# A change to a kernel

A Trainium2 kernel in raw Bass. Each change is traced through the code before it is run; then its result is given, and at the end why.

## The inputs

From the reference program:

~~~python
kernel_name = 'mk_vit_tower_d1_tok_img768_r4_67b490'
~~~

The reference program's inputs, by name, type and shape:

~~~text
x: float32 [64, 3, 128, 128]
L0_tok_conv_w: float32 [192, 3, 16, 16]
L0_tok_conv_b: float32 [192]
L0_tok_wq: float32 [192, 192]
L0_tok_bq: float32 [192]
L0_tok_wk: float32 [192, 192]
L0_tok_bk: float32 [192]
L0_tok_wv: float32 [192, 192]
L0_tok_bv: float32 [192]
L0_tok_wo: float32 [192, 192]
L0_tok_bo: float32 [192]
L0_attn_ln_gamma: float32 [192]
L0_attn_ln_beta: float32 [192]
L0_attn_uv_W: float32 [192, 896]
L0_attn_uv_b: float32 [896]
L0_attn_gamma_qk: float32 [2, 128]
L0_attn_beta_qk: float32 [2, 128]
L0_attn_w_rel: float32 [255]
L0_attn_o_W: float32 [384, 192]
L0_attn_o_b: float32 [192]
L0_ffn_Wr: float32 [8, 192]
L0_ffn_W1: float32 [8, 768, 192]
L0_ffn_b1: float32 [8, 768]
L0_ffn_W2: float32 [8, 192, 768]
L0_ffn_b2: float32 [8, 192]
L0_ffn_sW1: float32 [768, 192]
L0_ffn_sb1: float32 [768]
L0_ffn_sW2: float32 [192, 768]
L0_ffn_sb2: float32 [192]
~~~

## The kernel

This version passes the check below. Parts that the changes do not touch are left out, as marked.

~~~python
import math
from contextlib import ExitStack
import concourse.bass as bass
from concourse import mybir
F32 = mybir.dt.float32
F32R = mybir.dt.float32r
I32 = mybir.dt.int32
U32 = mybir.dt.uint32
ALU = mybir.AluOpType
ACT = mybir.ActivationFunctionType
AX = mybir.AxisListType
P = 128
# ... lines 13 to 18 left out
GT = 512
G = T // GT
# ... lines 21 to 39 left out
HT, HS = GT // 2, SUB // 2
# ... lines 41 to 44 left out
HALVES = 2 * G
HP = HK // 2
# ... lines 47 to 63 left out
def least(eng, sem, n):
    if not isinstance(n, int) or n > 0:
# ... lines 66 to 105 left out
def tower(nc, d, scope, psum):
# ... lines 107 to 189 left out
    out_rows = after_conv("out_rows", [P, 2, HS, EMB])
# ... lines 191 to 241 left out
    def ys_bank(m):
        return (0, 1)[m % 2] if m < HS * MIXED else (0, 1, 5)[m % 3]
# ... lines 244 to 282 left out
    ys_done, h2_plus, shared_ready, out_stored = sem("ys_done"), sem("h2_plus"), sem("shared_ready"), sem("out_stored")
# ... lines 284 to 351 left out
    def _(sp):
# ... lines 353 to 399 left out
        def load_h2(h):
            g, half = h // 2, h % 2
            sp.wait_ge(h2_kept, 16 * g + 16)
            least(sp, out_stored, 16 * (h - 1))
            sp.dma_start(out_rows[:, half], d["h2"][g, :, HS * half:HS * half + HS, :]).then_inc(h2_loaded[half], 16)
        def store(h):
            sp.wait_ge(shared_ready, HS * h + HS)
            sp.dma_start(d["out"][HT * h:HT * h + HT, :].rearrange("(s p) e -> p s e", p=P), out_rows[:, h % 2]).then_inc(out_stored, 16)
# ... lines 408 to 431 left out
        for h in range(HALVES):
            if h + 1 < HALVES:
# ... lines 434 to 440 left out
            else:
                load_h2(h)
                if h < HALVES - 1:
# ... lines 444 to 452 left out
        store(HALVES - 2)
        store(HALVES - 1)
# ... lines 455 to 461 left out
        sp.wait_ge(out_stored, 16 * HALVES)
    @block.gpsimd
    def _(pool):
# ... lines 465 to 476 left out
        def coef1(g):
            pool.wait_ge(var1_ready, g + 1)
            if not isinstance(g, int) or g > 0:
# ... lines 480 to 516 left out
        def both(g):
            add_b_gau(g - 1)
            coef1(g)
            coef2_of(g - 1)
            rope_second(g)
        def front(g):
            coef1(g)
            rope_second(g)
        def load_w2(experts):
            for e in experts:
                pool.dma_start(w2[:, e], d["w2"][:, e]).then_inc(w2_in, 16)
        def put_gates(part, k):
            a, b = PARTS[part]
            pool.tensor_copy(x3_all[:, a:b, EMB], gate[:, k, a:b]).then_inc(gate_set, 1)
        def send(part, k, gates):
            pool.wait_ge(gate_set, gates)
            for t in range(*PARTS[part]):
                pool.indirect_dma_start(out=d["slot_rows"], out_offset=bass.IndirectOffsetOnAxis(ap=rows[:, k, t:t + 1], axis=0),
                                        in_=x3_all[:, t, :], in_offset=None).then_inc(sent[part][k], 16)
        def all_sent(part, k):
            a, b = PARTS[part]
            pool.wait_ge(sent[part][k], 16 * (b - a))
        pool.wait_ge(weights_in, ALL_WEIGHTS)
        steady(pool, front, both)
        pool.wait_ge(chunk_done, KP * G)
        for n, (tile, value) in enumerate(((ones[:], 1.0), (x3_in[TAIL:REST, 1, :], 0.0), (x3_in[TAIL:TAIL + 1, 1, :], 1.0),
                                           (x3_in[REST - 1:REST, 1, :], 1.0))):
            pool.memset(tile, value).then_inc(ones_ready, 1)
            pool.wait_ge(ones_ready, n + 1)
        both(G - 1)
        pool.wait_ge(pads_in, 16 * (G + 2))
        pool.wait_ge(x3_kept, 16 * (G - 2))
        pool.wait_ge(rows_ready, 1)
        pool.wait_ge(gates_ready, 1)
        put_gates(0, 0)
        put_gates(1, 0)
        send(0, 0, 2)
        add_b_gau(G - 1)
        coef2_of(G - 1)
        send(1, 0, 2)
        all_sent(0, 0)
        put_gates(0, 1)
        send(0, 1, 3)
        all_sent(1, 0)
        put_gates(1, 1)
        send(1, 1, 4)
        pool.wait_ge(x3_kept, 16 * G)
        pool.wait_ge(rows_ready, 2)
        pool.wait_ge(gates_ready, 2)
        put_gates(2, 0)
        send(2, 0, 5)
        all_sent(0, 1)
        load_w2(range(0, 2))
        all_sent(2, 0)
        put_gates(2, 1)
        send(2, 1, 6)
        all_sent(1, 1)
        load_w2(range(2, 4))
        all_sent(2, 1)
# ... lines 576 to 582 stand in the diff
            pool.tensor_copy(meta[:, bass.ds(s, 1)].rearrange("p a j w -> p (a j) w"), x_slot[:, par, :, EMB:ROW]).then_inc(meta_ready, 1)
# ... lines 584 to 589 stand in the diff
                pool.tensor_copy(tokens[:, j:j + 1], meta[:, bass.ds(s, 1), j, 1]).then_inc(tokens_ready, 1)
                pool.wait_ge(tokens_ready, 2 * s + j + 1)
                pool.wait_ge(y_ready, 2 * s + j + 1)
                apart(pool, pool_passed)
                pool.indirect_dma_start(out=d["out"], out_offset=bass.IndirectOffsetOnAxis(ap=tokens[:, j:j + 1], axis=0),
                                        in_=y_slot[:, j, 1, :], in_offset=None, compute_op=ALU.add).then_inc(added, 16)
        take_meta(0, 0, 0)
        add_rows(0, 0, 0)
        slots(pool, add_rows)
        pool.wait_ge(added, 32 * SLOTS)
    @block.scalar
    def _(act):
        def round_patches(g, chunks=(0, KP)):
            least(act, patches_in, 16 * g)
            for c in range(*chunks):
                if isinstance(g, int) and g == 0:
                    act.wait_ge(first_patches_in[c // 2], 16)
                least(act, chunk_done, KP * g + c - RING + 1)
                act.activation(patch_hi[:, c % RING, :], patches[:, c, :], ACT.Copy).then_inc(patches_rounded, 1)
        def conv_out(g, j):
            if j == 0:
                act.wait_ge(conv_done, g + 1)
            else:
                act.wait_ge(chunk_done, KP * g + KP)
            least(act, v_done, 2 * g)
            for part in ([tok.hi[:]] if j == 0 else [tok.both[0:TAIL], tok.rest[0:TAIL]]):
                n = part.shape[0]
                act.activation(part, psum[0:n, j, :], ACT.Identity, bias=b_conv[0:n, j:j + 1]).then_inc(tok_hi, 1)
        def q_a_out(g):
            least(act, scores_done, SUB * g)
            act.wait_ge(qk_done, 3 * g + 1)
            for h in range(2):
                act.activation(q_a[:, :, h, :], images(psum[:, 2, :]), ACT.Copy, scale=head_mask[:, h:h + 1]).then_inc(qk_by_act, 1)
        def k_out(g):
            act.wait_ge(qk_done, 3 * g + 2)
            for a in range(2):
                act.activation(k_b[32 * a:32 * a + 32, a, :], psum[64 + 32 * a:96 + 32 * a, 3, :], ACT.Copy).then_inc(qk_by_act, 1)
            act.wait_ge(qk_done, 3 * g + 3)
            for a in range(2):
                act.activation(k_a[32 * a:32 * a + 32, a, :], psum[32 * a:32 * a + 32, 4, :], ACT.Copy).then_inc(qk_by_act, 1)
        def v_out(g, half):
            least(act, pv_done, SUB * g)
            act.wait_ge(v_done, 2 * g + half + 1)
            for i in range(2):
                act.activation(v_dest(half, i), v_src(half, i), ACT.Copy).then_inc(v_ready, 1)
        def exp(g, s):
            act.wait_ge(shifted, SUB * g + s + 1)
            x = probs[:, s % 2, :, :, :]
            act.activation(x, x, ACT.Exp).then_inc(exp_done, 1)
        def probs_t_out(g, s):
            act.wait_ge(probs_turned, SUB * g + s + 1)
            least(act, pv_done, SUB * g + s - 1)
            act.activation(probs_t[:, s % 2, 0:3, :], psum[:, score_banks(s), 0:384], ACT.Copy).then_inc(probs_t_act, 1)
        def att_t_out(g, s):
            act.wait_ge(att_turned, SUB * g + s + 1)
            least(act, proj_done, SUB * g + s - 1)
            act.activation(att_t[0:HC, s % 2, :, :].rearrange("p h (i q) -> p i h q", i=2),
                           psum[0:HC, 5, 0:2 * P].rearrange("p (i h q) -> p i h q", i=2, h=2), ACT.Copy)\
               .then_inc(att_t_ready, 1)
# ... lines 649 to 788 left out
        def hs_hi_out(h, pairs=range(HP)):
            least(act, ys_done, HS * h)
# ... lines 791 to 811 left out
        def last(g):
# ... lines 813 to 883 left out
            for h in range(MIXED, HALVES - 1):
# ... lines 885 to 888 left out
                if h in W1_SPLITS:
                    w1_hi_out(2 + W1_SPLITS.index(h))
        act.wait_ge(patch_weights_in, 32)
        act.activation(w_conv_hi[:], w_conv_raw, ACT.Copy).then_inc(w_conv_rounded, 1)
        round_patches(0)
        act.wait_ge(const_ready, N_CONST)
        act.wait_ge(qkv_in, 48)
        round_weights(act, w_qkv, qkv_raw, qkv_hi)
        act.wait_ge(rows_set, 3)
        for t in (tok, xn_t):
            act.activation(t.rest[TAIL:REST], biased[TAIL:REST].rearrange("p s n -> p (s n)"), ACT.Copy).then_inc(rows_copied, 1)
        conv_out(0, 0)
        conv_out(0, 1)
        act.wait_ge(weights_in, ALL_WEIGHTS)
        q_a_out(0)
        k_out(0)
        v_out(0, 0)
        v_out(0, 1)
        exp(0, 0)
        exp(0, 1)
        probs_t_out(0, 0)
        probs_t_out(0, 1)
        steady(act, front, both)
        last(G - 1)
        def x_t_out(s):
            act.wait_ge(x_turned, s + 1)
            least(act, h_done, HK // 2 * s)
            act.activation(xs_t.hi[:], psum[:, RANKS, 0:SLOT], ACT.Copy).then_inc(x_t_hi, 1)
            for part in (xs_t.both[0:TAIL], xs_t.rest[0:TAIL]):
                act.activation(part, psum[0:TAIL, RANKS, SLOT:2 * SLOT], ACT.Copy).then_inc(x_t_hi, 1)
        def h_out(s, par, b):
            least(act, y_done, 2 * s - 2)
            act.wait_ge(h_done, HK // 2 * s + b + 1)
            act.activation(h_t[par][:, 2 * b:2 * b + 2, :].rearrange("p c t -> p (c t)"), h_pair(b), ACT.Relu).then_inc(h_by_act, 1)
        def y_out(s):
            act.wait_ge(meta_ready, s + 1)
            least(act, added, 32 * s)
            for j in range(2):
                act.wait_ge(y_plain_ready, 2 * s + j + 1)
                act.activation(y_slot[:, j, 1, :], y_slot[:, j, 0, :], ACT.Copy, scale=meta[:, bass.ds(s, 1), j, 0]).then_inc(y_ready, 1)
        def w1_out(s):
            e = act.value_load(slot_expert[0:1, bass.ds(s, 1)], min_val=0, max_val=NE - 1)
            least(act, h_done, HK // 2 * s)
            for now, i in ((ws1.hi, 0), (ws1.both, 2)):
                act.activation(now[:], w1[:, bass.ds(4 * HID * e + HID * i, HID)], ACT.Copy).then_inc(w1_by_act, 1)
        def step(s, par, half):
            h_out(s, par, 0)
            w1_out(s + 1)
            x_t_out(s + 1)
            h_out(s, par, 2)
            y_out(s - 1)
        act.wait_ge(hs_done, HP * HALVES)
        act.wait_ge(table_ready, 1)
        w1_out(0)
        x_t_out(0)
        hs_hi_out(HALVES - 1)
        act.wait_ge(w1_lo, 2 * NE)
        h_out(0, 0, 0)
# ... lines 947 to 953 stand in the diff
    def _(pe):
        def mm(out, lhs, rhs, start, stop):
            return pe.matmul(out, lhs, rhs, start=start, stop=stop)
        def conv(g, chunks=(0, KP)):
            if chunks[0] == 0:
                least(pe, probs_t_act, SUB * g)
                least(pe, probs_t_dve, SUB * g)
            for c in range(*chunks):
                pe.wait_ge(patches_split, KP * g + c + 1)
                for j in range(2):
                    w_hi, w_lo = w_conv_hi[:, c, cut(j)], w_conv_lo[:, c, cut(j)]
                    x_hi, x_lo = patch_hi[:, c % RING, :], patch_lo[:, c % RING, :]
                    for i, (w, x) in enumerate(((w_hi, x_hi), (w_lo, x_hi), (w_hi, x_lo))):
                        m = mm(psum[0:(TAIL if j else P), j, :], w, x, c == 0 and i == 0, c == KP - 1 and i == 2)
                    if j == 0 and c == KP - 1:
                        m.then_inc(conv_done, 1)
                m.then_inc(chunk_done, 1)
        def two(out, lhs, rhs):
            mm(out, lhs(HC + 1, 0), rhs(HC + 1, 0), True, False)
            return mm(out, lhs(HC, 1), rhs(HC, 1), False, True)
        def qk(g, m):
            pe.wait_ge(tok_hi, 3 * g + 3)
            pe.wait_ge(tok_lo, 2 * g + 2)
            if m < 2:
                least(pe, probs_t_act, SUB * g - 1)
                least(pe, probs_t_dve, SUB * g - 1)
            else:
                least(pe, att_ready, 2 * SUB * g)
            product(pe, psum[:, 2 + m, :], w_qkv.weights(slice(P * m, P * m + P)), tok.activations(slice(0, GT))).then_inc(qk_done, 1)
        def v(g, half):
            for s in range(2):
                t = P * (2 * half + s)
                m = product(pe, psum[:, half, EMB * s:EMB * s + EMB], tok.activations(slice(t, t + P)),
                            w_qkv.weights(slice(2 * EMB, 3 * EMB)))
            m.then_inc(v_done, 1)
        def scores(g, s):
            pe.wait_ge(qk_by_act, 6 * g + 6)
            pe.wait_ge(qk_by_dve, 4 * g + 4)
            if s == 1:
                pe.wait_ge(v_ready, 4 * g + 4)
            if s >= 2:
                pe.wait_ge(probs_t_act, SUB * g + s - 1)
                pe.wait_ge(probs_t_dve, SUB * g + s - 1)
            for i in range(2):
                t = slice(P * s + L * i, P * s + L * i + L)
                out = psum[:, score_banks(s) + i, :]
                mm(out[:, 0:4 * L], q_a[:, 2 * s + i].rearrange("p h q -> p (h q)"), k_a[:, :, t], True, True)
                m = mm(out[:, 4 * L:6 * L], q_b[:, 2 * s + i].rearrange("p h q -> p (h q)"), k_b[:, :, t], True, True)
            m.then_inc(scores_done, 1)
        def turn_probs(g, s):
            pe.wait_ge(exp_done, SUB * g + s + 1)
            for a in range(PAIRS):
                out = psum[:, score_banks(s) + a // 3, P * (a % 3):P * (a % 3) + P]
                m = pe.transpose(out, probs[:, s % 2, a].rearrange("p i k -> p (i k)"), ident)
            m.then_inc(probs_turned, 1)
        def pv(g, s):
            pe.wait_ge(probs_t_act, SUB * g + s + 1)
            pe.wait_ge(probs_t_dve, SUB * g + s + 1)
# ... lines 1012 to 1028 left out
        def turn_xn(g, j):
            pe.wait_ge(xn_ready, SUB * g + SUB)
            if j == 0:
                least(pe, gated_ready, EC * g)
            else:
                least(pe, h2_ready, 2 * g - 1)
            if j:
                apart(pe, pe_passed)
            for s in range(SUB):
                m = pe.transpose(psum[0:(TAIL if j else P), 6 + j, P * s:P * s + P], xn[:, s, cut(j)], ident)
            m.then_inc(xn_turned, 1)
# ... lines 1040 to 1099 left out
        def front(g):
# ... lines 1101 to 1119 left out
            turn_xn(g, 0)
            turn_xn(g, 1)
# ... lines 1122 to 1138 left out
        def both(g):
# ... lines 1140 to 1168 left out
            turn_xn(g, 0)
            turn_xn(g, 1)
# ... lines 1171 to 1190 left out
        def hs(h, pairs=range(HP)):
            if h == 0 and 0 in pairs:
                pe.wait_ge(shared_hi, 3)
                pe.wait_ge(shared_lo, 2)
                pe.wait_ge(one_rows_copied, 1)
                pe.wait_ge(probs_t_act, SUB * G - 1)
                pe.wait_ge(probs_t_dve, SUB * G - 1)
            if h == MIXED:
                pe.wait_ge(h2_ready, 2 * G)
            pe.wait_ge(x_hi, 3 * h + 3)
            pe.wait_ge(x_lo, 2 * h + 2)
            for b in pairs:
                n = HP * h + b
                least(pe, hs_lo_ready, before(hs_bank, n))
                for i in range(2):
                    c = 2 * b + i
                    m = product(pe, psum[:, hs_bank(n), HT * i:HT * i + HT], ws1.weights(slice(P * c, P * c + P)), xs_t.activations(slice(0, HT)))
                m.then_inc(hs_done, 1)
        def ys(h, subtiles=range(HS)):
            if h == 0 and 0 in subtiles:
                pe.wait_ge(shared_hi, 4)
                pe.wait_ge(shared_lo, 3)
                pe.wait_ge(probs_t_act, SUB * G)
                pe.wait_ge(probs_t_dve, SUB * G)
            for s in subtiles:
                m = HS * h + s
                least(pe, shared_ready, before(ys_bank, m))
                if first_use(ys_bank, m) and ys_bank(m) == 5:
                    pe.wait_ge(logits_read, G)
                for c in range(HK):
                    if c % 2 == 0:
                        pe.wait_ge(hs_lo_ready, HP * h + c // 2 + 1)
                    for i, (h_part, w_part) in enumerate(((hs_hi, ws2_hi), (hs_hi, ws2_lo), (hs_lo, ws2_hi))):
                        mul = pe.matmul(psum[:, ys_bank(m), 0:EMB], h_part[:, c, P * s:P * s + P], w_part[:, c, :],
                                        start=(c == 0 and i == 0), stop=(c == HK - 1 and i == 2))
                mul.then_inc(ys_done, 1)
        def rank(batch):
            a, b = BATCHES[batch]
            pe.wait_ge(mask_ready, batch + 1)
            pe.wait_ge(ones_ready, 1)
            pe.wait_ge(att_ready, 2 * SUB * G)
            n = (b - a) * NE
            chosen_of = mask[:].rearrange("p t e -> p (t e)")[:, 0:n]
            pe.matmul(psum[:, RANKS, 0:n], tri, chosen_of, start=True, stop=True)
            pe.matmul(psum[:, RANKS, n:2 * n], ones[:], chosen_of, start=True, stop=True).then_inc(ranks_done, 1)
        def last(g):
            b = g - 1
            turn_att(g, 0)
            uv(b, 5)
            scores(g, 3)
            proj(g, 0)
            gqk(b)
            turn_att(g, 1)
            uv(b, 6)
            proj(g, 1)
            turn_probs(g, 2)
            uv(b, 7)
            pv(g, 2)
            turn_probs(g, 3)
            uv(b, 8)
            turn_att(g, 2)
            hs(0, (0,))
            kv(b, 0)
            pv(g, 3)
            proj(g, 2)
            hs(0, (1,))
            kv(b, 1)
            turn_att(g, 3)
            kv(b, 2)
# ... lines 1260 to 1272 stand in the diff
            ys(1, (1,))
            turn_x3(b, 0, SUB * g + SUB)
            uv(g, 2)
            turn_x3(b, 1, 0)
            hs(2, (0,))
            uv(g, 3)
            hs(2, (1,))
            uv(g, 4)
            route(b, (0, 1))
            route(b, (2, 3))
            hs(2, (2,))
            uv(g, 5)
            ys(2, (0,))
            gqk(g)
            ys(2, (1,))
            uv(g, 6)
            hs(3, (0,))
            uv(g, 7)
            hs(3, (1,))
            uv(g, 8)
            hs(3, (2,))
            kv(g, 0)
            ys(3, (0,))
            kv(g, 1)
            ys(3, (1,))
            kv(g, 2)
            hs(4)
            gau(g, 0, (0, 0))
            gau(g, 1, (0, 0))
            ys(4)
            hs(5, (0,))
            turn_x3(g, 0, SUB * g + SUB)
            hs(5, (1,))
            turn_x3(g, 1, 0)
            hs(5, (2,))
            ys(5, (0,))
            route(g, (0, 1))
            route(g, (2, 3))
            ys(5, (1,))
            for h in range(MIXED, HALVES):
# ... lines 1313 to 1320 stand in the diff
        pe.wait_ge(qkv_lo, 3)
        pe.wait_ge(rows_copied, 2)
        for m in range(3):
            qk(0, m)
        v(0, 0)
        v(0, 1)
        scores(0, 0)
        scores(0, 1)
        pe.wait_ge(weights_in, ALL_WEIGHTS)
        pe.wait_ge(const_ready, N_CONST)
        for n in range(2):
            for j in range(2):
                k = TAIL if j else P
                m = mm(psum[0:REST, 6 + n, :], beta[0:k, j, :], uv_raw[j][0:k, 512 * n:512 * n + 512], j == 0, j == 1)
        m.then_inc(fold_done, 1)
        turn_probs(0, 0)
        turn_probs(0, 1)
        pv(0, 0)
        scores(0, 2)
        pv(0, 1)
        steady(pe, front, both)
        last(G - 1)
        def expert(s):
            return pe.value_load(slot_expert[0:1, bass.ds(s, 1)], min_val=0, max_val=NE - 1)
        def turn_x(s, par, half):
            pe.wait_ge(x_slot_in[par], 16 * (half + 1))
            least(pe, x_t_lo, 2 * s)
            for j in range(2):
                pe.transpose(psum[:, RANKS, P * j:P * j + P], x_slot[:, par, j, 0:P], ident)
                m = pe.transpose(psum[0:TAIL, RANKS, SLOT + P * j:SLOT + P * j + P], x_slot[:, par, j, P:EMB], ident)
            m.then_inc(x_turned, 1)
        def h(s):
            pe.wait_ge(w1_by_act, 2 * s + 2)
            pe.wait_ge(w1_by_dve, 2 * s + 2)
            pe.wait_ge(x_t_hi, 3 * s + 3)
            pe.wait_ge(x_t_lo, 2 * s + 2)
            for b in range(HK // 2):
                if isinstance(s, int) and s == 0:
                    pe.wait_ge(hs_lo_ready, HP * HALVES - HP + b)
                least(pe, *((h_by_dve, s) if b == 1 else (h_by_act, 2 * s - 1 + b // 2)))
                for i in range(2):
                    c = 2 * b + i
                    m = product(pe, h_pair(b)[:, SLOT * i:SLOT * i + SLOT], ws1.weights(slice(P * c, P * c + P)), xs_t.activations(slice(0, SLOT)))
                m.then_inc(h_done, 1)
        def y(s, par, e):
            pe.wait_ge(h_by_act, 2 * s + 2)
            pe.wait_ge(h_by_dve, s + 1)
            for j in range(2):
                least(pe, y_plain_ready, 2 * s + j - 1)
                for c in range(HK):
                    m = pe.matmul(psum[:, j, 0:EMB], h_t[par][:, c, P * j:P * j + P],
                                  w2[:, bass.ds(e, 1), c, :].rearrange("p a n -> p (a n)"), start=(c == 0), stop=(c == HK - 1))
                m.then_inc(y_done, 1)
        def step(s, par, half):
            before = expert(s - 1)
            h(s)
            turn_x(s + 1, 1 - par, half + par)
# ... lines 1378 to 1384 stand in the diff
        pe.wait_ge(w2_in, 16 * NE)
        pe.wait_ge(table_ready, 1)
        pe.wait_ge(shared_ready, HS * HALVES)
        slots(pe, step)
        y(SLOTS - 1, 0, expert(SLOTS - 1))
    @block.vector
    def _(dve):
        def fold(ins, n):
            ins.then_inc(fold_ready, 1)
            dve.wait_ge(fold_ready, n)
        def rotary_tables():
            dve.wait_ge(rows_copied, 2)
            for q in range(2):
                fold(dve.tensor_scalar(rope_tab[:, 0, q, :], rope[:, 0, :], qk_gain[:, q, 0:1], 0.5, ALU.mult, ALU.mult), 5 * q + 1)
                fold(dve.tensor_scalar(rope_tab[:, 1, q, :], rope[:, 1, :], qk_gain[:, q, 1:2], 0.5, ALU.mult, ALU.mult), 5 * q + 2)
                fold(dve.tensor_scalar(rope_tab[:, 2, q, :], rope[:, 0, :], qk_shift[:, q, 0:1], None, ALU.mult), 5 * q + 3)
                fold(dve.tensor_scalar(biased[:, q, 0:L], rope[:, 1, :], qk_shift[:, q, 1:2], None, ALU.mult), 5 * q + 4)
                fold(dve.tensor_tensor(rope_tab[:, 2, q, :], rope_tab[:, 2, q, :], biased[:, q, 0:L], ALU.add), 5 * q + 5)
        def fold_norm():
            dve.wait_ge(fold_done, 1)
            fold(dve.tensor_scalar(uv_raw[0], uv_raw[0], gamma[:, 0:1], None, ALU.mult), 11)
            fold(dve.tensor_scalar(uv_raw[1], uv_raw[1], gamma[:, 1:2], None, ALU.mult), 12)
            raw = uv_raw[2][0:REST].rearrange("p (a b) -> p a b", a=2)
            fold(dve.scalar_tensor_tensor(raw, raw, gamma[0:REST, 2:3], psum[0:REST, 6:8, :], ALU.mult, ALU.add), N_FOLDS)
        def split_patches(g, chunks=(0, KP)):
            for c in range(*chunks):
                dve.wait_ge(patches_rounded, KP * g + c + 1)
                dve.tensor_tensor(patch_lo[:, c % RING, :], patches[:, c, :], patch_hi[:, c % RING, :].bitcast(F32), ALU.subtract).then_inc(patches_split, 1)
        def tok_lo_out(g, j):
            dve.wait_ge(tok_hi, 3 * g + (3 if j else 1))
            least(dve, v_done, 2 * g)
            hi, lo = (tok.both[0:TAIL], tok.both[TAIL:P]) if j else (tok.hi[:], tok.lo[:])
            n = hi.shape[0]
            dve.scalar_tensor_tensor(lo, psum[0:n, j, :], b_conv[0:n, j:j + 1], hi.bitcast(F32), ALU.add, ALU.subtract).then_inc(tok_lo, 1)
        def xn_lo_out(g, j):
            dve.wait_ge(xn_hi, 3 * g + (3 if j else 1))
            least(dve, uv_done, 9 * g)
            hi, lo = (xn_t.both[0:TAIL], xn_t.both[TAIL:P]) if j else (xn_t.hi[:], xn_t.lo[:])
            dve.tensor_tensor(lo, psum[0:hi.shape[0], 6 + j, :], hi.bitcast(F32), ALU.subtract).then_inc(xn_lo, 1)
        def qk_out(g):
            least(dve, scores_done, SUB * g)
            dve.wait_ge(qk_done, 3 * g + 2)
            for h in range(2):
                dve.tensor_scalar(q_b[0:64, :, h, :], images(psum[0:64, 3, :]), head_mask[0:64, h:h + 1], None, ALU.mult).then_inc(qk_by_dve, 1)
            dve.wait_ge(qk_done, 3 * g + 3)
            for a in range(2, 4):
                dve.tensor_copy(k_a[32 * a:32 * a + 32, a, :], psum[32 * a:32 * a + 32, 4, :]).then_inc(qk_by_dve, 1)
        def shift(g, s):
            dve.wait_ge(scores_done, SUB * g + s + 1)
            x = psum[:, score_banks(s):score_banks(s) + 2, 0:PAIRS * L].rearrange("p i (a k) -> p i a k", k=L)
            top = row_max[:, s % 2, :, :]
            dve.tensor_reduce(top, x, AX.X, ALU.max).then_inc(max_ready, 1)
            dve.wait_ge(max_ready, SUB * g + s + 1)
            least(dve, probs_turned, SUB * g + s - 1)
            dve.tensor_tensor(probs[:, s % 2].rearrange("p a i k -> p i a k"), x, top.unsqueeze(3).broadcast_to([P, 2, PAIRS, L]), ALU.subtract)\
                .then_inc(shifted, 1)
        def probs_t_out(g, s):
            dve.wait_ge(probs_turned, SUB * g + s + 1)
            least(dve, pv_done, SUB * g + s - 1)
# ... lines 1444 to 1457 left out
        def moments1(g, s):
            dve.wait_ge(h1_ready, SUB * g + s + 1)
            if s == 0 and (not isinstance(g, int) or g > 0):
# ... lines 1461 to 1615 left out
        def pick(batch, k):
            a, b = BATCHES[batch]
            n = b - a
            logits, at = logits_all[:, a:b], at_expert[:, 0:n]
            if batch == 0 and k == 0:
                dve.wait_ge(scores_done, SUB * G)
            dve.wait_ge(logits_read, b // SUB)
            link(dve.tensor_reduce(top[:, k, 0:n], logits, AX.X, ALU.max))
            link(dve.tensor_tensor(place[:, 0:n], logits, by_expert(top[:, k, 0:n], n), ALU.is_lt))
            link(dve.scalar_tensor_tensor(place[:, 0:n], place[:, 0:n], float(NE), by_token(experts_iota, n), ALU.mult, ALU.add))
            link(dve.tensor_reduce(at, place[:, 0:n], AX.X, ALU.min))
            link(dve.tensor_tensor(chosen[:, k, 0:n], by_token(experts_iota, n), by_expert(at, n), ALU.is_equal))
            if k == 0:
                link(dve.scalar_tensor_tensor(logits, chosen[:, 0, 0:n], -FAR, logits, ALU.mult, ALU.add))
            else:
                dve.tensor_tensor(gap[:, 0:n], top[:, 1, 0:n], top[:, 0, 0:n], ALU.subtract).then_inc(gap_ready, 1)
                dve.tensor_tensor(mask[:, 0:n], chosen[:, 0, 0:n], chosen[:, 1, 0:n], ALU.add).then_inc(mask_ready, 1)
# ... lines 1633 to 1684 left out
        def x_lo_out(h):
            dve.wait_ge(x_hi, 3 * h + 3)
            least(dve, hs_done, HP * h)
            dve.tensor_tensor(xs_t.lo[:], x3_in[:, 0, :], xs_t.hi[:].bitcast(F32), ALU.subtract).then_inc(x_lo, 1)
            dve.tensor_tensor(xs_t.both[TAIL:P], x3_in[0:TAIL, 1, :], xs_t.both[0:TAIL].bitcast(F32), ALU.subtract).then_inc(x_lo, 1)
        def hs_lo_out(h, pairs=range(HP)):
            least(dve, ys_done, HS * h)
# ... lines 1692 to 1696 left out
        def ys_out(h, subtiles=range(HS)):
            if 0 in subtiles:
                dve.wait_ge(h2_loaded[h % 2], 16 * (h // 2 + 1))
                dve.wait_ge(bias_scaled, 1)
                dve.tensor_tensor(out_rows[:, h % 2], out_rows[:, h % 2], bs2[:].unsqueeze(1).broadcast_to([P, HS, EMB]), ALU.add).then_inc(h2_plus, 1)
                dve.wait_ge(h2_plus, h + 1)
            for s in subtiles:
                m = HS * h + s
                dve.wait_ge(ys_done, m + 1)
                row = out_rows[:, h % 2, s, :]
                dve.scalar_tensor_tensor(row, psum[:, ys_bank(m), 0:EMB], 0.1 * TOPK, row, ALU.mult, ALU.add)\
                   .then_inc(shared_ready, 1)
        def w1_lo_out(e):
            dve.wait_ge(w1_hi, 3 * e + 1)
            dve.tensor_tensor(of_expert(e, 1), w1_raw[RAW_OF[e]][0], of_expert(e, 0).bitcast(F32), ALU.subtract).then_inc(w1_lo, 1)
            dve.wait_ge(w1_hi, 3 * e + 2)
            rest_lo(of_expert(e, 3, REST), w1_raw[RAW_OF[e]][2][0:REST]).then_inc(w1_lo, 1)
        def expert_ends():
            head = slice(0, 1)
            link(dve.tensor_tensor(padded[:], counts[head, 2, :], region_starts[head], ALU.subtract))
            link(dve.tensor_scalar(padded_i[:], padded[:], float(SLOT - 1), None, ALU.add))
            link(dve.tensor_single_scalar(padded_i[:], padded_i[:], -SLOT, ALU.bitwise_and))
            link(dve.tensor_copy(padded[:], padded_i[:]))
            link(dve.tensor_copy(ends[:, 0], padded[:]))
            last = 0
            for hop in (1, 2, 4):
                link(dve.tensor_tensor(ends[:, 1 - last, hop:], ends[:, last, hop:], ends[:, last, :NE - hop], ALU.add))
                link(dve.tensor_copy(ends[:, 1 - last, :hop], ends[:, last, :hop]))
                last = 1 - last
            link(dve.tensor_scalar(jump[:], padded[:], -1.0, float(REGION), ALU.mult, ALU.add))
        def slot_experts():
            head, last = slice(0, 1), 1
            link(dve.tensor_tensor(past[:], slot_starts[head].unsqueeze(2).broadcast_to([1, SLOTS + 1, NE]),
                                   ends[:, last].unsqueeze(1).broadcast_to([1, SLOTS + 1, NE]), ALU.is_ge))
            link(dve.tensor_reduce(slot_expert_f[:], past[:], AX.X, ALU.add))
            link(dve.tensor_scalar(slot_expert[:], slot_expert_f[:], float(NE - 1), None, ALU.min))
            link(dve.tensor_tensor(past[:], past[:], jump[:].unsqueeze(1).broadcast_to([1, SLOTS + 1, NE]), ALU.mult))
            link(dve.tensor_reduce(slot_row_f[:], past[:], AX.X, ALU.add))
            link(dve.tensor_tensor(slot_row_f[:], slot_row_f[:], slot_starts[head], ALU.add))
            dve.tensor_scalar(slot_row[:], slot_row_f[:], float(NE * REGION), None, ALU.min).then_inc(table_ready, 1)
        def last(g):
            b = g - 1
            normalise(g, 1)
            rope_out(b)
            silu(b, 5)
            shift(g, 3)
            kern_out(b)
            silu(b, 6)
            shared_weights(0)
            probs_t_out(g, 2)
            silu(b, 7)
            normalise(g, 2)
            shared_weights(1)
            probs_t_out(g, 3)
            x_lo_out(0)
            silu(b, 8)
            pick(0, 0)
            shared_weights(2)
            hs_lo_out(0, (0,))
            gate_out(b, 0)
# ... lines 1757 to 1770 stand in the diff
            xn_lo_out(g, 0)
            xn_lo_out(g, 1)
            ys_out(0)
            h2_out(b, 1)
            moments2(b, 16 * g)
            hs_lo_out(1)
            x_lo_out(2)
            silu(g, 0)
            at = prefix(0)
            silu(g, 1)
            place_rows(0, at)
            gates(0)
            ys_out(1)
            silu(g, 2)
            hs_lo_out(2, (0,))
            silu(g, 3)
            hs_lo_out(2, (1,))
            rope_first(g)
            silu(g, 4)
            logits_out(b)
            hs_lo_out(2, (2,))
            x_lo_out(3)
            rope_out(g)
            silu(g, 5)
            ys_out(2, (0,))
            kern_out(g)
            ys_out(2, (1,))
            silu(g, 6)
            hs_lo_out(3, (0,))
            silu(g, 7)
            hs_lo_out(3, (1,))
            silu(g, 8)
            hs_lo_out(3, (2,))
            x_lo_out(4)
            gate_out(g, 0)
            ys_out(3, (0,))
            gate_out(g, 1)
            ys_out(3, (1,))
            gate_out(g, 2)
            hs_lo_out(4)
            x_lo_out(5)
            h2_out(g, 0)
            h2_out(g, 1)
            moments2(g, 16 * g + 8)
            w1_lo_out(0)
            ys_out(4)
            hs_lo_out(5)
            x_lo_out(6)
            logits_out(g)
            ys_out(5)
            w1_lo_out(1)
            pick(1, 0)
            pick(1, 1)
            hs_lo_out(6)
            x_lo_out(7)
            read_ranks(1)
            at = prefix(1)
            place_rows(1, at)
            gates(1)
            ys_out(6)
            w1_lo_out(2)
            for h in range(MIXED + 1, HALVES - 1):
                hs_lo_out(h)
                x_lo_out(h + 1)
                if h == HALVES - 2:
                    break
                ys_out(h)
                if h == HALVES - 5:
                    expert_ends()
                if h == HALVES - 4:
                    slot_experts()
                if h in W1_SPLITS:
                    w1_lo_out(2 + W1_SPLITS.index(h))
        dve.wait_ge(w_conv_rounded, 1)
        dve.tensor_tensor(w_conv_lo[:], w_conv_raw, w_conv_hi[:].bitcast(F32), ALU.subtract).then_inc(w_conv_split, 1)
        split_patches(0)
        dve.wait_ge(const_ready, N_CONST)
        rest_of_weights(dve, w_qkv, qkv_raw, qkv_hi, qkv_lo)
        tok_lo_out(0, 0)
        tok_lo_out(0, 1)
        dve.wait_ge(weights_in, ALL_WEIGHTS)
        rotary_tables()
        qk_out(0)
        shift(0, 0)
        shift(0, 1)
        probs_t_out(0, 0)
        probs_t_out(0, 1)
        normalise(0, 0)
        shift(0, 2)
        steady(dve, front, both)
        last(G - 1)
        def x_lo_of_slot(s):
            dve.wait_ge(x_t_hi, 3 * s + 3)
            least(dve, h_done, HK // 2 * s)
            dve.tensor_tensor(xs_t.lo[:], psum[:, RANKS, 0:SLOT], xs_t.hi[:].bitcast(F32), ALU.subtract).then_inc(x_t_lo, 1)
            dve.tensor_tensor(xs_t.both[TAIL:P], psum[0:TAIL, RANKS, SLOT:2 * SLOT], xs_t.both[0:TAIL].bitcast(F32), ALU.subtract).then_inc(x_t_lo, 1)
        def h_out(s, par):
            least(dve, y_done, 2 * s - 2)
# ... lines 1869 to 1874 stand in the diff
                least(dve, y_ready, 2 * s + j - 1)
                dve.tensor_tensor(y_slot[:, j, 0, :], psum[:, j, 0:EMB],
                                  b2[:, bass.ds(e, 1), :].rearrange("p a n -> p (a n)"), ALU.add).then_inc(y_plain_ready, 1)
        def w1_out(s):
            e = dve.value_load(slot_expert[0:1, bass.ds(s, 1)], min_val=0, max_val=NE - 1)
            least(dve, h_done, HK // 2 * s)
            for now, i, n in ((ws1.lo, 1, P), (ws1.rest, 3, REST)):
                dve.tensor_copy(now[:], w1[0:n, bass.ds(4 * HID * e + HID * i, HID)]).then_inc(w1_by_dve, 1)
        def step(s, par, half):
            h_out(s, par)
            w1_out(s + 1)
            x_lo_of_slot(s + 1)
            y_out(s - 1)
        dve.wait_ge(table_ready, 1)
        dve.wait_ge(b2_in, 16)
        dve.wait_ge(hs_done, HP * HALVES)
        w1_out(0)
        x_lo_of_slot(0)
        ys_out(HALVES - 2)
        hs_lo_out(HALVES - 1)
        dve.wait_ge(w1_hi, 3 * NE)
        h_out(0, 0)
# ... lines 1897 to 1903 stand in the diff
    import numpy as np
    a = {k: np.asarray(v) for k, v in x.items()}
    def halves(w, bias=None):
        n = w.shape[1]
        t = np.zeros((HC + 1, 2, n), w.dtype)
        t[:HC] = w.reshape(2, HC, n).transpose(1, 0, 2)
        if bias is not None:
            t[HC, 0] = bias
        return t
    def packed(w, bias):
        t = np.zeros((P, 3, w.shape[1]), w.dtype)
        t[:, 0] = w[:P]
        t[:TAIL, 1] = t[TAIL:, 1] = t[:TAIL, 2] = w[P:]
        t[TAIL, 2] = t[REST - 1, 2] = bias
        return t
    def columns(v):
        return np.stack([v[:P], np.concatenate([v[P:], v[P:]])], 1)
    side = IMG // PATCH
    patches = a["x"].reshape(G, B // G, CH, side, PATCH, side, PATCH).transpose(0, 2, 4, 6, 1, 3, 5)
    patches = patches.reshape(G, KP, P, GT).transpose(0, 2, 1, 3)
    w_conv = a["L0_tok_conv_w"].reshape(EMB, KP, P).transpose(2, 1, 0)
    wq, wk, wv, wo = (a[f"L0_tok_w{c}"].T for c in "qkvo")
    bq, bk, bv, bo = (a[f"L0_tok_b{c}"] for c in "qkvo")
    w_qkv = packed(np.concatenate([wq, wk[:, P:], wk[:, :P], wv], 1), np.concatenate([bq, bk[P:], bk[:P], bv]))
    w_o = halves(wo.reshape(PAIRS, 2, HD, EMB).transpose(1, 0, 2, 3).reshape(EMB, EMB), bo)
    uv, uvb = a["L0_attn_uv_W"], a["L0_attn_uv_b"]
    swap = (np.arange(S_GAU) + S_GAU // 2) % S_GAU
    base_cols = 2 * E_GAU + swap
    w_uv = packed(np.concatenate([uv, uv[:, base_cols]], 1), np.concatenate([uvb, uvb[base_cols]]))
    ln_gamma = np.ones((P, 3), np.float32)
    ln_gamma[:, 0:2] = columns(a["L0_attn_ln_gamma"])
    ln_gamma[:TAIL, 2] = a["L0_attn_ln_gamma"][P:]
    ln_beta = np.zeros((P, 2, REST), np.float32)
    ln_beta[:, 0, [TAIL, REST - 1]] = a["L0_attn_ln_beta"][:P, None]
    ln_beta[:TAIL, 1, [TAIL, REST - 1]] = a["L0_attn_ln_beta"][P:, None]
    w_route = np.zeros((P, 2, NE), np.float32)
    w_route[:, 0] = a["L0_ffn_Wr"].T[:P]
    w_route[:TAIL, 1] = a["L0_ffn_Wr"].T[P:]
    gq, bqk = a["L0_attn_gamma_qk"], a["L0_attn_beta_qk"]
    pair_up = lambda v: np.stack([v.T, v[:, swap].T], 2)
    half = S_GAU // 2
    inv_freq = np.power(np.float32(10000.0), -np.arange(half, dtype=np.float32) / half).astype(np.float32)
    angle = (np.arange(L, dtype=np.float32)[None, :] * inv_freq[:, None]).astype(np.float32)
    cos, sin = np.cos(angle), np.sin(angle)
    rope = np.stack([np.concatenate([cos, cos]), np.concatenate([-sin, sin])], 1)
    m, n = np.meshgrid(np.arange(P), np.arange(P), indexing="ij")
    inside = (m // L) == (n // L)
    rel = a["L0_attn_w_rel"][np.where(inside, m - n + L - 1, 0)]
    rel_bias = np.where(inside, rel, np.float32(-1e30))
    head_mask = np.zeros((P, 2), np.float32)
    for h in range(2):
        head_mask[(np.arange(P) // HD) % 2 == h, h] = HD ** -0.5
    consts = np.concatenate([
        np.eye(P), np.triu(np.ones((P, P)), 1), np.tile(np.arange(NE), (P, 1)), np.tile(REGION * np.arange(NE), (P, 1)),
        np.tile(SLOT * np.arange(SLOTS + 1), (P, 1)), np.where(np.arange(P) == TAIL, 0.0, -1.0)[:, None],
    ], 1)
    pad_rows = np.zeros((PIECE, ROW), np.float32)
    pad_rows[:, EMB + 1] = T + np.arange(PIECE) % SLOT
    token_ids = (np.arange(NT)[None, :] * P + np.arange(P)[:, None]).astype(np.float32)
# ... lines 1963 to 1981 left out
~~~

## The check

Each version is built for the chip and then run in the instruction-level simulator with its race detector on. The run must end, and the outputs must be finite and agree with the reference within bounds. A version can fail by a data race, a semaphore race, a deadlock, NaN or inf, wrong values, a read of memory that it has not written, or a refusal by the build. The simulator fills memory that was never written with NaN and refuses most reads of bytes that still belong to an earlier tile. The race detector takes semaphore waits and drains, with what follows from them, as order. Queue order serves between TensorE's matmuls and transposes, except in the row-tile case below; on another engine it does not order a compute instruction's write after an earlier compute instruction's read, whatever the distance. It also counts as data races, when nothing orders them, two engines on one PSUM bank and 32-partition quadrant, reads included; two matmuls from different row tiles of one tiling mode into one bank and quadrant; and two Pool instructions in which different Q7 cores both read or both write the same 16 partitions, the cores being counted from each operand's start partition. A wait on an engine's compute instruction covers its earlier compute instructions. Most reads of SBUF or PSUM bytes last written under another tensor's name are refused, padding included.

## Change 1, to the kernel above

~~~diff
--- before.py
+++ after.py
@@ -576,7 +576,6 @@
         pool.wait_ge(w1_hi, 3 * 6)
         pool.wait_ge(w1_lo, 2 * 6)
         load_w2(range(4, NE))
-        pool.wait_ge(out_stored, 16 * HALVES)
         def take_meta(s, par, half):
             pool.wait_ge(x_slot_in[par], 16 * (half + 1))
             apart(pool, pool_passed)
@@ -584,6 +583,8 @@
         def add_rows(s, par, half):
             take_meta(s + 1, 1 - par, half + par)
             pool.wait_ge(meta_ready, s + 1)
+            if isinstance(s, int) and s == 0:
+                pool.wait_ge(out_stored, 16 * HALVES)
             least(pool, added, 32 * s)
             for j in range(2):
                 apart(pool, pool_passed)
@@ -947,7 +948,6 @@
         w1_out(1)
         x_t_out(1)
         h_out(0, 0, 2)
-        act.wait_ge(out_stored, 16 * HALVES)
         slots(act, step)
         y_out(SLOTS - 1)
     @block.tensor
@@ -1260,13 +1260,14 @@
             proj(g, 3)
             hs(0, (2,))
             gau(b, 0, (0, 0))
-            rank(0)
             ys(0, (0,))
+            hs(1, (0,))
+            ys(0, (1,))
             turn_xn(g, 0)
             turn_xn(g, 1)
-            ys(0, (1,))
+            rank(0)
             gau(b, 1, (3 * g + 1, 2 * g + 1))
-            hs(1)
+            hs(1, (1, 2))
             uv(g, 0)
             ys(1, (0,))
             uv(g, 1)
@@ -1313,8 +1314,8 @@
                 hs(h)
                 if h == MIXED:
                     rank(1)
-                if h < HALVES - 2:
-                    ys(h)
+                if h < HALVES - 1:
+                    ys(h, range(HS) if h < HALVES - 2 else (0,))
         pe.wait_ge(w_conv_split, 1)
         conv(0)
         pe.wait_ge(qkv_hi, 3)
@@ -1378,7 +1379,7 @@
             y(s - 1, 1 - par, before)
         pe.wait_ge(ranks_read, len(BATCHES))
         turn_x(0, 0, 0)
-        ys(HALVES - 2)
+        ys(HALVES - 2, (1,))
         h(0)
         turn_x(1, 1, 0)
         ys(HALVES - 1)
@@ -1757,14 +1758,14 @@
             normalise(g, 3)
             hs_lo_out(0, (1,))
             gate_out(b, 1)
-            pick(0, 1)
             gate_out(b, 2)
             for s in range(SUB):
                 moments1(g, s)
             moments1_end(g, 16 * g - 8)
             hs_lo_out(0, (2,))
+            x_lo_out(1)
+            pick(0, 1)
             xn_out(g)
-            x_lo_out(1)
             shared_bias()
             read_ranks(0)
             h2_out(b, 0)
@@ -1869,6 +1870,8 @@
             dve.wait_ge(h_done, HK // 2 * s + 2)
             dve.tensor_scalar(h_t[par][:, 2:4, :].rearrange("p c t -> p (c t)"), h_pair(1), 0.0, None, ALU.max).then_inc(h_by_dve, 1)
         def y_out(s):
+            if isinstance(s, int) and s == 0:
+                dve.wait_ge(out_stored, 16 * HALVES)
             e = dve.value_load(slot_expert[0:1, bass.ds(s, 1)], min_val=0, max_val=NE - 1)
             for j in range(2):
                 dve.wait_ge(y_done, 2 * s + j + 1)
@@ -1897,7 +1900,6 @@
         w1_out(1)
         x_lo_of_slot(1)
         ys_out(HALVES - 1)
-        dve.wait_ge(out_stored, 16 * HALVES)
         slots(dve, step)
         y_out(SLOTS - 1)
 def lay_out(x):
~~~

### Trace

1. The hunks in order.
 - Pool: `pool.wait_ge(out_stored, 16 * HALVES)` moves from before `take_meta(0, 0, 0)` into `add_rows`, under static `s == 0`.
 - Activation: the `out_stored` wait before `slots(act, step)` is removed.
 - PE `last`: `rank(0)` moves from before `ys(0, (0,))` to after `turn_xn(g, 1)`. `hs(1, (0,))` moves up between the two halves of `ys(0)`. `hs(1, (1, 2))` stays in the old place.
 - PE tail loop: `ys(HALVES - 2, (0,))` now follows `hs(HALVES - 2)`, and only `(1,)` is left after `turn_x(0, 0, 0)`.
 - Vector `last`: `pick(0, 1)` moves later and `x_lo_out(1)` earlier, both before `xn_out(g)`.
 - Vector `y_out`: the `out_stored` wait goes in under static `s == 0`, and the one before `slots(dve, step)` is removed.

2. Pool wait. The first scatter-add into `d["out"]` is in `add_rows(0, 0, 0)`, called with the integer 0. The guard therefore holds, and the wait comes ahead of the `indirect_dma_start` with `compute_op=ALU.add`. Later adds follow in the Pool stream. `take_meta(0)` and `take_meta(1)` now run before the wait and write `meta`. The allocation of `meta` is left out, so an alias with `out_rows` cannot be judged. The DRAM order closes with the moved wait.

3. Activation wait. `y_out(0)` on this engine writes `y_slot[:, j, 1, :]` after `act.wait_ge(y_plain_ready, 2 * s + j + 1)`. The Vector engine increments `y_plain_ready` after its own guarded wait, provided that the guard fires. The Vector `y_out(0)` is called from `step(1, ...)` inside `slots`, whose body is left out. If it passes a register for the first trip, the wait disappears. Whether `y_slot` shares bytes with `out_rows` is not printed either, so this remains open.

4. PE tail. Take HS = 2 and HP = 3 (HT = 256, six column blocks of `hs`). `ys(HALVES - 2, (0,))` waits on `hs_lo_ready` up to `3 * (HALVES - 2) + 3`. On Vector, the trip `h == HALVES - 2` runs `hs_lo_out(h)` first, then `x_lo_out(h + 1)`, then breaks. `hs_lo_out(HALVES - 2)` asks for `ys_done >= 2 * (HALVES - 2)`, which is met by earlier ys calls. The bank release `before(ys_bank, m)` concerns use m - 3, in half HALVES - 4, and Vector's `ys_out(HALVES - 4)` precedes this point. No cycle arises there. `hs(HALVES - 1)` then waits on `x_lo`, which does not depend on reading the new ys result.

5. Could `turn_x(0, 0, 0)` overwrite the unread ys bank? It writes bank `RANKS`. `rank` waits `att_ready >= 2 * SUB * G`, as `qk` does for bank 4, which suggests `RANKS` is 4, outside (0, 1, 5). The constant is left out. The increment order of `ys_done` is preserved: subtile 0, then subtile 1.

6. PE middle, new order: `hs(0, (2,))`, `gau(b, 0)`, `ys(0, (0,))`, `hs(1, (0,))`, `ys(0, (1,))`, `turn_xn(g, 0)`, `turn_xn(g, 1)`, `rank(0)`, `gau(b, 1)`.
 Vector, new order: `hs_lo_out(0, (2,))`, `x_lo_out(1)`, `pick(0, 1)`, `xn_out(g)`, `shared_bias()`, `read_ranks(0)`, `h2_out(b, 0)`, `xn_lo_out(g, 0)`, and so on.

7. `hs(1, (0,))` needs `x_hi >= 6` and `x_lo >= 4`. `x_lo_out(1)` needs `hs_done >= 3`, which `hs(0, (2,))` completes, and `x_hi >= 6`. Activation's `last` is left out. If it places the `xn` rounding before the rounding of half 1, a cycle would arise, but the printed lines do not decide that.

8. `rank(0)` waits `mask_ready >= 1`, set at the end of `pick(0, 1)`. Vector reaches `pick(0, 1)` after `x_lo_out(1)`, whose waits concern half 0 of hs and half 1 of x. That side gives no dependence on `rank`.

9. What does `turn_xn(g, 1)` wait for, now that it stands ahead of `rank(0)`? Its lines are `pe.wait_ge(xn_ready, SUB * g + SUB)` and, for j = 1, `least(pe, h2_ready, 2 * g - 1)`. In `last`, g = G - 1, so the value is 2G - 3.
 Counting `h2_ready`: there are two `h2_out` calls per group, and `hs` at `MIXED` waits `2 * G` for all groups, so each call gives 1. After `h2_out(b - 1, 1)` with b = G - 2 the count is 2(G - 2) = 2G - 4. The value 2G - 3 needs `h2_out(b, 0)`, the first one of group b.

10. Where is `h2_out(b, 0)`? On Vector, after `read_ranks(0)`. That routine takes the rank results out of PSUM. Its body is left out, but the only signal in `rank` for that data is `ranks_done`, incremented by the second matmul: `.then_inc(ranks_done, 1)`. Without that wait, the passing version would have a Vector read racing a TensorE write. In the old order `rank(0)` was issued before both `turn_xn` calls, so `read_ranks(0)` could finish, `h2_out(b, 0)` could run, and PE could pass `turn_xn(g, 1)`.

11. In the new order PE stops at `turn_xn(g, 1)` on `h2_ready >= 2G - 3`. Vector passes `xn_out(g)` and `shared_bias()` and stops in `read_ranks(0)` on `ranks_done >= 1`. The `rank(0)` that would give it stands behind PE's wait. The Trainium skill (TensorE page) says that only weight loads are pulled ahead of matmuls, and the matmuls stay in program order. Vector's queue is strict FIFO, so `h2_out(b, 0)` cannot overtake. This is a two-engine cycle.

12. Can another increment lift `h2_ready`? The later `h2_out(b, 1)`, `h2_out(g, 0)` and `h2_out(g, 1)` stand behind `read_ranks(0)` too. `rank` is called only with 0 here and with 1 at `h == MIXED`, later on PE. Nothing breaks the cycle.

13. Weighing. The open points in steps 2, 3, 5 and 7 rest on left-out lines, and the `out_stored` points come after this place in the run. The cycle in step 11 holds on every schedule and is met first, in `last(G - 1)`. The forecast is a deadlock between PE's `turn_xn(g, 1)` and Vector's `read_ranks(0)`.

Verdict before the run: it deadlocks (chance of passing: 4 in 100).

### Result

The version deadlocked.

~~~text
DeadlockException: Deadlock detected!
simulate(): machine quiescent with 9 timeline(s) still parked — deadlock:
  Core 0: DVE waits for PE, PE waits for DVE.
  The program has branches, so an instruction said to be still to come may never run.
  Core 0: DVE is stuck at I-6519 (TensorCopy, kernel.py:1640): ranks_done (Sem204) is 0 and must be >= 1. PE I-3680 (Matmult, kernel.py:1235) would add 1, but comes 7 instructions after I-3671, where PE is stuck; 1 more instruction would add to it.
  Core 0: PE is stuck at I-3671 (EventSemaphore, just before kernel.py:1038): h2_ready (Sem172) is 12 and must be >= 13. DVE I-6530 (TensorTensor, kernel.py:1515) would add 1, but comes 6 instructions after I-6519, where DVE is stuck; 3 more instructions would add to it.
  Core 0: ACT is stuck at I-1762 (EventSemaphore, just before kernel.py:665): xn_turned (Sem124) is 15 and must be >= 16. PE I-3675 (Matmult, kernel.py:1038) would add 1, but comes 4 instructions after I-3671, where PE is stuck.
  Core 0: PL is stuck at I-732 (EventSemaphore, just before kernel.py:512): var2_ready (Sem173) is 6 and must be >= 7. DVE I-6562 (TensorScalarPtr, kernel.py:1527) would add 1, but comes 28 instructions after I-6519, where DVE is stuck; 1 more instruction would add to it.
  Core 0: SP is stuck at I-312 (DMACopy, kernel.py:407): shared_ready (Sem200) is 0 and must be
~~~

## Trying a fix

Steps 9 to 11 found this: `h2_ready` is 12 and PE needs 13 (2G - 3, so G is 8) at `turn_xn(g, 1)`, while DVE needs `ranks_done` >= 1 before `h2_out(b, 0)`. The repair must issue `rank(0)` ahead of that wait; `rank(1)` follows its `h2_ready` wait harmlessly.

~~~diff
--- before.py
+++ after.py
@@ -1264,7 +1264,7 @@
             hs(1, (0,))
             ys(0, (1,))
+            rank(0)
             turn_xn(g, 0)
             turn_xn(g, 1)
-            rank(0)
             gau(b, 1, (3 * g + 1, 2 * g + 1))
             hs(1, (1, 2))
~~~

`rank(0)` needs `mask_ready` >= 1, given by `pick(0, 1)`, which Vector runs before `xn_out(g)` and `read_ranks(0)`. PE therefore gives `ranks_done` without needing `h2_out(b, 0)`, and the cycle is gone. The later `pick(0, 1)` and the early `hs(1, (0,))` stay. The risks are hidden ones: a bank shared by the early `hs(1, (0,))`, and the moved `out_stored` waits, whose guard in `y_out` rests on the left-out body of `slots`. A pass is more likely than not. Chance of passing: 77 in 100.

The patched version passed the check.

The run confirms that `rank(0)` ahead of both `turn_xn` calls cures the cycle; the patched version was not run on a chip. "The repair must issue `rank(0)` ahead of that wait" is too strong: `h2_out(b, 0)` ahead of `read_ranks(0)` on Vector is another candidate, untested. The patch gives up `turn_xn(g, 0)` ahead of `rank(0)`. The body of `slots` is left out, so the printed lines do not show how the guard in `y_out` is reached; the pass covers all the remaining edits together, and no hunk is proven alone.

## Why change 1 failed

The deciding rule is in-order issue: the Trainium skill (TensorE: Matmul & The Clock Gate) says that PE pulls only weight loads ahead while matmuls keep program order, and that the Vector queue is strict FIFO. Before the change, `rank(0)` stood ahead of both `turn_xn` calls, so its signal did not depend on the `h2_ready` wait in `turn_xn(g, 1)`. A chip would hang too (not run).

The trace in hindsight. The forecast was right, by the true cause, and steps 9 to 11 decided it. Step 12's three later `h2_out` calls match "3 more instructions would add to it".

Step 10 inferred the wait inside the left-out `read_ranks`, and the message bears it out. Step 7's doubt is settled: PE passed `hs(1, (0,))` and Vector passed `x_lo_out(1)` before stopping. Steps 2, 3 and 5 rested on left-out lines (`meta`, `slots`, `RANKS`). The failing run stopped before the places of steps 2 and 3 and the `turn_x` of step 5, but the patched version keeps these edits and passed in the simulator.

To carry over. When a producer such as `rank(0)` is moved later on an in-order engine, list every wait it now stands behind, and check whether the increment that meets each wait depends, directly or through other engines, on that producer's own signal.
